# A change to a kernel

A Trainium2 kernel in raw Bass. Each change is traced through the code before it is run; then its result is given, and at the end why.

## The inputs

From the reference program:

~~~python
kernel_name = 'mk_conv_seq_d4_conv_nhwc768_r4_a6371a'
~~~

The reference program's inputs, by name, type and shape:

~~~text
x: float32 [4, 16, 16, 192]
L0_conv_norm1_g: float32 [192]
L0_conv_norm1_b: float32 [192]
L0_conv_qkv_w: float32 [192, 576]
L0_conv_qkv_b: float32 [576]
L0_conv_proj_w: float32 [192, 192]
L0_conv_proj_b: float32 [192]
L0_conv_rel_pos_h: float32 [27, 16]
L0_conv_rel_pos_w: float32 [27, 16]
L0_conv_norm2_g: float32 [192]
L0_conv_norm2_b: float32 [192]
L0_conv_mlp_w1: float32 [192, 768]
L0_conv_mlp_b1: float32 [768]
L0_conv_mlp_w2: float32 [768, 192]
L0_conv_mlp_b2: float32 [192]
L1_conv_wq: float32 [192, 576]
L1_conv_bq: float32 [576]
L1_conv_wk: float32 [192, 576]
L1_conv_bk: float32 [576]
L1_conv_wv: float32 [192, 576]
L1_conv_bv: float32 [576]
L1_conv_rel_pos_0: float32 [31, 48]
L1_conv_rel_pos_1: float32 [31, 48]
L1_conv_wo: float32 [576, 192]
L1_conv_bo: float32 [192]
L1_conv_ln1_scale: float32 [192]
L1_conv_ln1_offset: float32 [192]
L1_conv_ln2_scale: float32 [192]
L1_conv_ln2_offset: float32 [192]
L1_conv_w1: float32 [192, 768]
L1_conv_b1: float32 [768]
L1_conv_w2: float32 [768, 192]
L1_conv_b2: float32 [192]
L2_conv_g1: float32 [192]
L2_conv_beta1: float32 [192]
L2_conv_w_qkv: float32 [192, 576]
L2_conv_b_qkv: float32 [576]
L2_conv_w_proj: float32 [192, 192]
L2_conv_b_proj: float32 [192]
L2_conv_rel_pos_h: float32 [27, 16]
L2_conv_rel_pos_w: float32 [27, 16]
L2_conv_g2: float32 [192]
L2_conv_beta2: float32 [192]
L2_conv_w_fc1: float32 [192, 768]
L2_conv_b_fc1: float32 [768]
L2_conv_w_fc2: float32 [768, 192]
L2_conv_b_fc2: float32 [192]
L3_conv_w1: float32 [2, 8, 24, 24]
L3_conv_b1: float32 [2, 8, 24]
L3_conv_w2: float32 [2, 8, 24, 24]
L3_conv_b2: float32 [2, 8, 24]
~~~

## The kernel

This version passes the check below. Parts that the changes do not touch are left out, as marked.

~~~python
from contextlib import ExitStack
import numpy as np
import concourse.bass as bass
from concourse import mybir
F32 = mybir.dt.float32
F32R = mybir.dt.float32r
ALU = mybir.AluOpType
ACT = mybir.ActivationFunctionType
AX = mybir.AxisListType
NB, IMG, C = 4, 16, 192
TOK = IMG * IMG
NT = NB * TOK
TILES = NT // 128
CK = C // 2
HEADS, HALF = 12, 6
FF = 4 * C
FM = FF // 128
BIG = 2.0 ** 100
EDGE = 14
INNER = EDGE * EDGE
HALF_IN = INNER // 2
RIGHT = IMG * (IMG - EDGE)
BORDER = IMG * IMG - INNER
EDGES = 2 * BORDER
FIRST_EDGE = NB * INNER
PAD_KEYS = INNER - (IMG - EDGE) ** 2
FIRST_PAD = FIRST_EDGE + EDGES
PROBS = 2 * FIRST_EDGE + 2 * EDGES + 4 * EDGES
# ... lines 29 to 37 stand in the diff
        self.pads = IMG % window != 0
        self.dim = HEADS * head_dim
        self.scale = head_dim ** -0.5
        self.per_chunk = CK // head_dim
        self.chunks = HEADS // self.per_chunk
# ... lines 43 to 45 left out
        self.ones = slice(16, 17) if head_dim == 16 else slice(0, 33, 32)
# ... lines 47 to 114 left out
        for i, (_, _, window) in enumerate(border()):
# ... lines 116 to 124 left out
    at = FIRST_EDGE + k * (EDGES + PAD_KEYS)
    return slice(at, at + EDGES)
def inner_keys(b, part=None):
    if part is None:
        return slice(b * INNER, (b + 1) * INNER)
    return slice(b * INNER + part * HALF_IN, b * INNER + (part + 1) * HALF_IN)
def pad_keys_of(pc):
    half = PAD_KEYS // 2
    return slice(FIRST_PAD + pc * half, FIRST_PAD + (pc + 1) * half)
def fourier():
    pos = np.arange(IMG)
    h, w, kh, kw = np.meshgrid(pos, pos, pos, np.arange(FREQ), indexing="ij")
    ang = 2 * np.pi * ((h * kh + w * kw) % IMG) / IMG
    cos, sin = np.cos(ang).reshape(TOK, MODES) / IMG, np.sin(ang).reshape(TOK, MODES) / IMG
    weight = np.tile(np.where((np.arange(FREQ) == 0) | (np.arange(FREQ) == FREQ - 1), 1.0, 2.0), IMG)
# ... lines 140 to 147 stand in the diff
        self.base = [sum(per_layer[:i]) for i in range(len(per_layer) + 1)]
        self.step = step
    def at(self, layer, i):
        return self.sem, self.step * (self.base[layer] + i + 1)
SLOTS = max(L.ring for L in LAYERS)
MAX_BANK, TR_BANK, O_BANK = (0, 1), 5, (6, 7)
def alternate(main, extra):
    taken = 0
    for i, step in enumerate(main):
# ... lines 157 to 176 left out
def windowed_attention(L):
# ... lines 178 to 190 left out
    for h in range(HEADS):
        first = h - L.pv_heads
# ... lines 193 to 225 left out
def whole_attention(L):
# ... lines 227 to 246 left out
    for h in range(0, HEADS, 2):
# ... lines 248 to 254 left out
        first = 1 if h else 4
# ... lines 256 to 258 left out
        for step, filled in alternate(main, fill):
# ... lines 260 to 276 left out
    for step in steps:
# ... lines 278 to 284 left out
def attention_steps(L):
# ... lines 286 to 300 left out
    out += [("down", t, 0, 4 + t % 4) for t in range(4)]
    banks = (2, 3, 0, 1, 2, 3)
    out += [(step, m, 1, banks[m]) for m in range(FM) for step in ("up_hi", "up_lo", "up", "gelu")]
    down = [("down", t, 0, 4 + t % 4) for t in range(4, TILES)]
# ... lines 305 to 312 stand in the diff
        if step[0] == "max" and not L.pads:
            banks[step[:3]] = MAX_BANK[(L.max_units * step[1] + step[2]) % 2]
        elif step[0] == "maxT" and not L.pads:
            banks[step[:3]] = TR_BANK
        elif step[0] in ("max", "maxT"):
# ... lines 318 to 323 left out
        for step, i, u, bank in attention_steps(L):
# ... lines 325 to 331 left out
def _build(nc, ctx, io, out):
    def sb(where, name, shape, dt=F32):
        return where.enter_context(nc.sbuf_tensor(name, shape, dt))
    def count(name, per_layer, step=1):
        return Count(nc, ctx, name, per_layer, step)
    X = sb(ctx, "X", [128, TILES, C])
# ... lines 338 to 344 left out
    STAT = sb(ctx, "STAT", [128, TILES, 6])
    MV = sb(ctx, "MV", [128, TILES, 2])
# ... lines 347 to 352 left out
    WQKV = sb(ctx, "WQKV", [128, 2, 3 * max(L.dim for L in LAYERS)])
    COL = [sb(ctx, f"COL{L.index}", [128, 8 + 2 * L.chunks + FM]) for L in LAYERS]
    SKB = [sb(ctx, f"SKB{L.index}", [CK, L.chunks]) for L in LAYERS]
    VB = [sb(ctx, f"VB{L.index}", [128, L.dim]) for L in LAYERS]
    B2 = [sb(ctx, f"B2_{L.index}", [128, C]) for L in LAYERS]
    RB = [sb(ctx, f"RB{L.index}", [CK, 2, L.rel, L.per_chunk]) for L in LAYERS]
    PS = ctx.enter_context(nc.psum_tensor("PS", [128, 8, 512], F32))
    mem = []
    for L in LAYERS:
# ... lines 362 to 406 left out
        m["W2"] = sb(frame, f"W2_{n}", [128, FM, C])
        with ExitStack() as shared:
            m["W1R"] = sb(shared, f"W1R{n}", [128, 2, FF])
        m["XLO"] = sb(frame, f"XLO{n}", [128, NT], F32R)
        m["XF"] = sb(frame, f"XF{n}", [128, 2, 512])
        frame.close()
        mem.append(m)
# ... lines 414 to 429 stand in the diff
        return [f(L) for L in LAYERS] + [0]
    dve_step = ctx.enter_context(nc.semaphore("dve_step"))
    x_in = [count(f"x_in{half}", [1, 0, 0, 0], 16) for half in range(2)]
    warm_tile = count("warm_tile", [1, 0, 0, 0])
# ... lines 434 to 440 left out
    spectral_in = count("spectral_in", [0, 0, 0, 5], 16)
# ... lines 442 to 461 left out
    two = per(lambda L: 2 * L.chunks)
# ... lines 463 to 468 left out
    both = per(lambda L: 0 if L.pads else L.chunks)
    rel_psum, rel_hi_done, rel_done = (count(x, both) for x in ("rel_psum", "rel_hi_done", "rel_done"))
    one = per(lambda L: L.chunks)
# ... lines 472 to 484 left out
    pv_done = count("pv_done", per(lambda L: HEADS // L.pv_heads * L.pv_steps))
    o_copied = count("o_copied", per(lambda L: 2 * L.groups - 2))
    one_group = per(lambda L: L.groups - 1)
    sums_inv = count("sums_inv", per(lambda L: 2 * L.groups - 2 if L.pads else 0))
    o_done = count("o_done", per(lambda L: 2 * L.groups - 2))
    o_last = count("o_last", [2, 2, 2, 0])
    proj_psum = count("proj_psum", [TILES] * 3 + [0])
    x_mid = count("x_mid", [TILES] * 3 + [0])
    x_biased = count("x_biased", [2] * 3 + [0])
    up_psum = count("up_psum", [2 * FM] * 3 + [0])
# ... lines 495 to 511 stand in the diff
        return max_row_in[h % 2].at(L.index, (h // 2 + 1) * L.max_dmas - 1)
    def chunk_read(L, c, part):
        return [aug_at(L, h, part) for h in range(c * L.per_chunk, (c + 1) * L.per_chunk)]
    def values(L, t, h):
# ... lines 516 to 529 left out
    def by_window(ap, b=NB):
        first = b * INNER
# ... lines 532 to 552 left out
        src = PS[0:rows, bank, :].rearrange("r (x b y) -> r b y x", b=NB, x=8)
# ... lines 554 to 563 left out
    def _(sp):
# ... lines 565 to 567 left out
        sp.dma_start(IDN[:, :], io["idn"]).then_inc(idn_in.sem, 16)
        for dst, src in ((EPS[:, :], io["eps"]), (COL[0][:, :], io["col0"])):
            sp.dma_start(dst, src).then_inc(first_in.sem, 16)
        def load_wqkv(n):
            rows = CK if LAYERS[n].pads else 128
            sp.dma_start(WQKV[0:rows, :, 0:3 * LAYERS[n].dim], io[f"wqkv{n}"]).then_inc(wqkv_in.sem, 16)
        def load_constants(L):
            n, m = L.index, mem[L.index]
            rows = L.rows - L.rel_row
            sp.dma_start(m["KC"], io[f"kc{n}"]).then_inc(masks_in.sem, 16)
            if L.pads:
                sp.dma_start(m["QM"], io["qm"]).then_inc(masks_in.sem, 16)
# ... lines 580 to 594 left out
        def load_proj(n):
            sp.dma_start(mem[n]["WP"][:, :, :], io[f"wp{n}"]).then_inc(wp_in.sem, 16)
        def load_columns(n):
            for dst, src in ((RB[n][:, :, :, :], io[f"rb{n}"]), (VB[n][:, :], io[f"vb{n}"].partition_broadcast(128)),
                             (B2[n][:, :], io[f"b2_{n}"].partition_broadcast(128)),
                             (COL[n][:, :], io[f"col{n}"]))[:3 if n == 0 else 4]:
                sp.dma_start(dst, src).then_inc(const_in.sem, 16)
# ... lines 602 to 605 left out
        for L, step, h, u, bank in all_steps():
            n, m = L.index, mem[L.index]
            if step == "aug":
# ... lines 609 to 619 left out
                for dst, src in moves:
                    sp.dma_start(raw(dst), raw(src)).then_inc(aug_in["q"][s].sem, 16)
# ... lines 622 to 627 left out
                for dst, src in moves:
                    sp.dma_start(raw(dst), raw(src)).then_inc(aug_in["k"][s].sem, 16)
# ... lines 630 to 634 left out
                else:
                    sp.wait_ge(*rel_done.at(n, 2 * (c // 2) + 1))
                    moves = []
                    for tile, row in ((0, 2 * hd), (1, L.rel_row)):
                        for axis in range(2):
                            first = (2 * axis + c % 2) * 2 * L.win + i
                            moves.append((m["QA"][row + axis * L.win:row + (axis + 1) * L.win, tile, s, :],
                                          m["REL"][first:first + 2 * L.win - 1:L.per_chunk, tile, :]))
                for dst, src in moves:
                    sp.dma_start(raw(dst), raw(src)).then_inc(aug_in["rel"][s].sem, 16)
            elif step == "maxT" and L.pads:
                s, p = h % L.ring, h % 2
                row = m["QA"][L.max_row:L.rows, 0, s, :]
                sp.wait_ge(*maxT_done.at(n, h))
                for dst, src in ((row[:, 0:FIRST_EDGE], m["NR"][0:4 * NB, p, 0:HALF_IN]),
                                 (row[:, FIRST_EDGE:], m["NR"][4 * NB:, p, :])):
                    sp.dma_start(raw(dst), raw(src)).then_inc(max_row_in[p].sem, 16)
            elif step == "weights":
# ... lines 653 to 655 left out
                sp.dma_start(m["W1R"][:, :, :], io[f"w1_{n}"]).then_inc(mlp_in.sem, 16)
                sp.dma_start(m["W2"][:, :, :], io[f"w2_{n}"]).then_inc(mlp_in.sem, 16)
            elif step == "proj" and h == 0 and u == 0:
                if n + 1 < len(LAYERS):
                    sp.wait_ge(*k_done.at(n, 2 * L.chunks - 1))
                    load_wqkv(n + 1)
# ... lines 662 to 670 stand in the diff
                    load_constants(LAYERS[n + 1])
            elif step == "down" and h == TILES - 1 and n + 1 < len(LAYERS):
                sp.wait_ge(*x_end.at(n, TILES - 1))
                load_proj(n + 1)
        for half in range(2):
            t = TILES // 2
            sp.wait_ge(*y_done.at(3, (half + 1) * t - 1))
            sp.dma_start(out[half * t * 128:(half + 1) * t * 128, :].rearrange("(t p) c -> p t c", p=128),
                         Y[:, half * t:(half + 1) * t, :]).then_inc(y_out.sem, 16)
        sp.wait_ge(*y_out.at(3, 1))
    @block.gpsimd
    def _(pool):
        def prepare(L):
            n, m = L.index, mem[L.index]
            if n:
                pool.wait_ge(*x_mid.at(n - 1, TILES - 1))
# ... lines 687 to 691 left out
        def ones_of(L):
            m = mem[L.index]
            v = m["V"][:, :, 0:HEADS * L.vcol].rearrange("p t (h d) -> p t h d", h=HEADS)
            for t in range(L.vtiles):
# ... lines 696 to 699 left out
                ins = nc.gpsimd.memset(v[:, t, :, L.ones], 1.0)
            ins.then_inc(v_ones.sem, 1)
# ... lines 702 to 710 left out
        for L, step, i, u, bank in all_steps():
            n, m = L.index, mem[L.index]
            if step in ("q", "k") and u == 1 and not (L.pads and (step == "q" or i == 0)):
# ... lines 714 to 726 left out
                nc.gpsimd.tensor_tensor(part[:, 2 if L.pads else 1, :], whole, part[:, 0, :].bitcast(F32),
                                        ALU.subtract).then_inc(lo_done.sem, 1)
            elif step == "turn" and i == 0 and L.pads:
                pool.wait_ge(*xt_done.at(n, 2 * u + 1))
                for k in range(2):
                    for dst, src in zip(by_window(m["XP"][:, k, :]), by_place(image(XT[:, k, :]))):
                        ins = nc.gpsimd.tensor_copy(dst[:, 2 * u:2 * u + 2], src[:, 2 * u:2 * u + 2])
                ins.then_inc(xp_done.sem, 1)
# ... lines 735 to 745 left out
            elif step == "divide" and L.pads:
                for k in range(2):
                    pool.wait_ge(*sums_inv.at(n, 2 * i + k))
                    o = m["OT"][:, i, k * 512:(k + 1) * 512]
                    nc.gpsimd.tensor_tensor(o, OS[:, k, :], o, ALU.mult).then_inc(o_done.sem, 1)
            elif step == "ln" and i == 1:
                if n and u == 0:
                    pool.wait_ge(*columns_at(n))
                pool.wait_ge(*xn_done.at(n, TILES + 4 * u + 3))
                for t in range(4 * u, 4 * u + 4):
                    ins = nc.gpsimd.tensor_tensor(X[:, t, :], X[:, t, :], B2[n][:, :], ALU.add)
                ins.then_inc(x_biased.sem, 1)
# ... lines 758 to 774 stand in the diff
        nc.scalar.activation(WARM[:, :], EPS[:, :], ACT.Sqrt)
        for L, step, i, u, bank in all_steps():
            n, m = L.index, mem[L.index]
            if step == "ln":
                s, tiles = i, slice(4 * u, 4 * u + 4)
                e = 1 if L.eps == 1e-6 else 0
                act.wait_ge(*mean_var.at(n, 2 * s + u))
                nc.scalar.activation(STD[:, tiles], MV[:, tiles, 1], ACT.Sqrt, bias=EPS[:, e:e + 1])\
# ... lines 783 to 785 left out
            elif step == "turn":
# ... lines 787 to 792 left out
                for k in range(2):
                    act.wait_ge(*xt_psum.at(n, 4 * s + 2 * u + k))
                    nc.scalar.activation(x[:, k, u * 512:(u + 1) * 512], PS[0:rows, bank + k, :], ACT.Identity,
                                         scale=g[:, k:k + 1], bias=g[:, 2 + k:3 + k]).then_inc(xt_done.sem, 1)
                if parts:
# ... lines 798 to 802 left out
                    nc.scalar.activation(full[:, 0, :], PS[:, bank, :], ACT.Identity,
                                         scale=g[:, 0:1], bias=g[:, 2:3]).then_inc(x_full.sem, 1)
                    nc.scalar.activation(full[64:128, 1, :], PS[64:128, bank + 1, :], ACT.Identity,
                                         scale=g[64:128, 1:2], bias=g[64:128, 3:4]).then_inc(x_full.sem, 1)
            elif step in ("q", "k"):
# ... lines 808 to 815 left out
                dst = (q_of(L, i) if step == "q" else m["k"])[:, u * 512:(u + 1) * 512]
# ... lines 817 to 819 left out
                else:
# ... lines 821 to 827 left out
                    for dst, src in pieces:
                        ins = nc.scalar.activation(dst, src, ACT.Identity, bias=SKB[n][:, i:i + 1], scale=L.scale)
                    ins.then_inc(k_done.sem, 1)
            elif step == "rel":
# ... lines 832 to 835 left out
                for dst, src in rel_views(L, m, step, u, bank, 0):
                    ins = nc.scalar.activation(dst, src, ACT.Copy)
                ins.then_inc(rel_hi_done.sem, 1)
            elif step in ("rh", "rw"):
# ... lines 840 to 843 left out
                for dst, src in rel_views(L, m, step, u, bank, 0):
                    ins = nc.scalar.activation(dst, src, ACT.Copy)
                ins.then_inc((rh_hi_done if step == "rh" else rw_hi_done).sem, 1)
            elif step == "scores":
# ... lines 848 to 850 left out
                if L.pads:
# ... lines 852 to 855 left out
                    size, at, wide = ((HALF_IN, 2 * k * INNER, 2 * INNER) if k < 4 else
                                      (EDGES, 2 * FIRST_EDGE, 2 * EDGES) if k == 4 else
                                      (L.pc, 2 * FIRST_EDGE + 2 * EDGES, 4 * EDGES))
                    dst, src = m["PT"][0:size, h % 4, at:at + wide], PS[0:size, bank, 0:wide]
                else:
                    if h >= 2:
                        act.wait_ge(*pv_done.at(n, L.pv_steps * (h // 2 - 1) + 2 * (k // 2) + 1))
                    dst, src = m["PT"][:, h % 2, k % 2, (k // 2) * 512:(k // 2 + 1) * 512], PS[:, bank, :]
                act.wait_ge(*scores_psum.at(n, j))
                nc.scalar.activation(dst, src, ACT.Exp).then_inc(probs_done.sem, 1)
# ... lines 866 to 869 left out
            elif step == "copy_o":
# ... lines 871 to 875 left out
                for k in range(2):
# ... lines 877 to 880 left out
                    for dst, src in pieces:
                        ins = nc.scalar.activation(dst, src, ACT.Copy)
                    ins.then_inc(o_copied.sem, 1)
            elif step == "gelu":
                j = FM * u + i
                act.wait_ge(*up_psum.at(n, j))
# ... lines 887 to 904 stand in the diff
        def link(ins):
            steps[0] += 1
            ins.then_inc(dve_step, 1)
            dve.wait_ge(dve_step, steps[0])
        def low_tokens(L, s, u):
            n, m = L.index, mem[L.index]
            cols, low = slice(u * 512, (u + 1) * 512), slice(64, 128)
            full, rest = (m["XF"], m["XLO"]) if s else (m["XFA"], m["XLA"])
            parts = [(rest[:, cols], full[:, 0, :], XR[:, 0, cols]),
                     (XR[low, 1, cols], full[low, 1, :], XR[low, 1, cols])]
            for k, (lo, x, hi) in enumerate(parts):
                dve.wait_ge(*x_full.at(n, half_at(L, s, u) + k))
                nc.vector.tensor_tensor(lo, x, raw(hi), ALU.subtract).then_inc(xlo_done.sem, 1)
        nc.vector.memset(mem[0]["OT"][:, 0, 0:128], 1.0).then_inc(warm_tile.sem, 1)
        for L, step, i, u, bank in all_steps():
            n, m = L.index, mem[L.index]
            if step == "ln":
# ... lines 922 to 924 left out
                for t in tiles:
                    if s == 1:
                        dve.wait_ge(*x_mid.at(n, t))
                    elif n:
                        dve.wait_ge(*x_end.at(n - 1, t))
                    ins = nc.vector.bn_stats(STAT[:, t, :], X[:, t, :])
                link(ins)
                for t in tiles:
                    ins = nc.vector.bn_aggr(MV[:, t, :], STAT[:, t, :])
                ins.then_inc(mean_var.sem, 1)
# ... lines 935 to 941 left out
                if 2 * n + s:
                    last = 4 * s + 2 * u + 1 - 4
                    dve.wait_ge(*(xt_psum.at(n, last) if s else xt_psum.at(n - 1, last + 8)))
                for t in tiles:
                    nc.vector.tensor_scalar(XN[:, t, :], X[:, t, :], MV[:, t, 0:1], RSTD[:, t:t + 1],
                                            ALU.subtract, ALU.mult).then_inc(xn_done.sem, 1)
# ... lines 948 to 951 left out
            elif step == "wsplit":
# ... lines 953 to 960 left out
                nc.vector.tensor_tensor(low, raw_w, raw(high), ALU.subtract).then_inc(wq_lo.sem, 1)
            elif step == "v":
# ... lines 963 to 975 left out
                ins.then_inc(v_done.sem, 1)
            elif step == "q" and i == 0 and u == 0:
                dve.wait_ge(*(columns_at(n) if n else first_in.at(0, 1)))
                nc.vector.tensor_scalar(SKB[n][:, :], COL[n][0:CK, 8 + L.chunks:8 + 2 * L.chunks], L.scale,
                                        None, ALU.mult).then_inc(skb_done.sem, 1)
# ... lines 981 to 1010 left out
            elif step in ("rh", "rw", "rel"):
# ... lines 1012 to 1016 left out
                ins.then_inc(done.sem, 1)
            elif step == "max":
# ... lines 1019 to 1028 left out
                nc.vector.tensor_reduce(dst, src, AX.X, ALU.max, negate=True).then_inc(max_done.sem, 1)
                if u == L.max_units - 1:
# ... lines 1031 to 1039 left out
                    for full, hi, lo in parts:
                        ins = nc.vector.tensor_copy(hi, full)
                    ins.then_inc(max_hi.sem, 1)
                    dve.wait_ge(*max_hi.at(n, h))
                    for full, hi, lo in parts:
                        ins = nc.vector.tensor_tensor(lo, full, hi.bitcast(F32), ALU.subtract)
                    ins.then_inc(max_lo.sem, 1)
# ... lines 1047 to 1053 left out
            elif step == "inverse":
# ... lines 1055 to 1060 left out
                inv = m["SUMS"][:, u, 0:16]
# ... lines 1062 to 1066 left out
                else:
                    link(back)
                    nc.vector.tensor_tensor(turned, OS[:, u, :], turned, ALU.mult).then_inc(o_done.sem, 1)
            elif step == "norm":
# ... lines 1071 to 1074 left out
                inv = m["SUMS"][:, 0, i * 16:(i + 1) * 16] if L.pads else m["SUMS"][:, i, 0:16]
# ... lines 1076 to 1082 left out
                for dst, src, by in pieces:
                    ins = nc.vector.tensor_tensor(dst, src, by, ALU.mult)
                ins.then_inc(o_last.sem, 1)
            elif step == "proj" and u == 1:
                dve.wait_ge(*proj_psum.at(n, i))
                nc.vector.tensor_tensor(X[:, i, :], X[:, i, :], PS[:, bank, 0:C], ALU.add).then_inc(x_mid.sem, 1)
            elif step == "down":
                if i % 4 == 0:
# ... lines 1091 to 1122 stand in the diff
        def claim(bank, event):
            if bank in free_by:
                pe.wait_ge(*free_by[bank])
            free_by[bank] = event
        def mm(dst, lhsT, rhs, start, stop, loose=False):
            return nc.tensor.matmul(dst, lhsT, rhs, start=start, stop=stop, skip_group_check=loose)
        def five(dst, high, low, cols, rest, begun=False, tokens_first=False):
            pairs = [(XR[:, 0, cols], high[:, 0, :]), (XR[:, 0, cols], low[:, 0, :]), (rest[:, cols], high[:, 0, :]),
                     (XR[:, 1, cols], high[:, 1, :]), (XR[:, 1, cols], low[:, 1, :])]
            for k, (x, w) in enumerate(pairs):
                if k >= 2 or not begun:
                    last = mm(dst, *((x, w) if tokens_first else (w, x)), k == 0, k == 4)
            return last
        pe.wait_ge(*warm_tile.at(0, 0))
        for _ in range(18):
            mm(PS[:, 7, 0:128], mem[0]["OT"][:, 0, 0:128], mem[0]["OT"][:, 0, 0:128], True, True)
        pe.wait_ge(*idn_in.at(0, 0))
        for L, step, i, u, bank in all_steps():
            n, m, D = L.index, mem[L.index], L.dim
            if step == "turn":
                s = i
                for k in range(2):
                    claim(bank + k, x_full.at(n, half_at(L, s, u) + k) if in_parts(L, s) else xt_done.at(n, 2 * u + k))
                    for t in range(4):
                        if in_parts(L, s):
                            pe.wait_ge(*xn_done.at(n, TILES * s + 4 * u + t))
                            for row, ch in ((0, slice(0, 128)),) if k == 0 else ((0, slice(128, C)), (64, slice(128, C))):
                                last = mm(PS[row:row + ch.stop - ch.start, bank + k, t * 128:(t + 1) * 128],
                                          XN[:, 4 * u + t, ch], IDN[:, :], True, True)
                            continue
                        pe.wait_ge(*xn_done.at(n, TILES * s + 4 * u + t))
                        last = nc.tensor.transpose(PS[0:CK, bank + k, t * 128:(t + 1) * 128],
                                                   XN[:, 4 * u + t, k * CK:(k + 1) * CK], IDN[:, :])
                    last.then_inc(xt_psum.sem, 1)
            elif step == "v":
                t, rows = i, v_rows(L, i)
                pe.wait_ge(*(xp_done.at(n, 1) if L.pads else xt_done.at(n, 2 * (t // 4) + 1)))
                wide = min(D, 288)
                if not L.pads:
# ... lines 1162 to 1165 left out
                    for g in range(D // wide):
                        claim(bank + g, v_done.at(n, t))
                        part = slice(g * wide, (g + 1) * wide)
                        last = five(PS[0:rows, bank + g, 0:wide], high[:, :, part], low[:, :, part],
                                    slice(t * 128, (t + 1) * 128), m["XLA"], tokens_first=True)
                    last.then_inc(v_psum.sem, 1)
# ... lines 1172 to 1181 left out
                last.then_inc(v_psum.sem, 1)
# ... lines 1183 to 1305 left out
            elif step == "pv":
# ... lines 1307 to 1332 left out
                else:
# ... lines 1334 to 1336 left out
                    for e in range(2):
# ... lines 1338 to 1341 left out
                        for pc in range(2):
                            at = 2 * FIRST_EDGE + 2 * EDGES + (2 * pc + e) * EDGES
                            for h in pair:
                                last = mm(o[h, e][:, 2 * INNER:], m["BV"][:, h, :],
                                          m["PT"][0:L.pc, h % 4, at:at + EDGES], False, pc == 1, True)
                last.then_inc(pv_done.sem, 1)
            elif step == "proj":
# ... lines 1349 to 1355 left out
                for g in groups:
                    last = mm(PS[:, bank, 0:C], m["OT"][:, g, t * 128:(t + 1) * 128], m["WP"][:, g, :],
                              g == 0, g == L.groups - 1)
                if u:
                    last.then_inc(proj_psum.sem, 1)
            elif step == "up_hi":
# ... lines 1362 to 1366 left out
                ff, cols = slice(i * 128, (i + 1) * 128), slice(u * 512, (u + 1) * 512)
# ... lines 1368 to 1371 left out
            elif step == "up_lo":
                ff, cols = slice(i * 128, (i + 1) * 128), slice(u * 512, (u + 1) * 512)
                pe.wait_ge(*xlo_done.at(n, half_at(L, 1, u)))
                mm(PS[:, bank, :], m["W1"][:, 0, 0, ff], m["XLO"][:, cols], False, False)
            elif step == "up":
                ff, cols = slice(i * 128, (i + 1) * 128), slice(u * 512, (u + 1) * 512)
                pe.wait_ge(*xlo_done.at(n, half_at(L, 1, u) + 1))
                mm(PS[:, bank, :], m["W1"][:, 0, 1, ff], XR[:, 1, cols], False, False)
                mm(PS[:, bank, :], m["W1"][:, 1, 1, ff], XR[:, 1, cols], False, True).then_inc(up_psum.sem, 1)
            elif step == "down":
                t = i
                pe.wait_ge(*gelu_done.at(n, FM * (t // 4 + 1) - 1))
                claim(bank, x_end.at(n, t))
                for g in range(FM):
# ... lines 1386 to 1428 stand in the diff
    def cols(v, parts):
        return v.reshape(-1, parts).T
    def rows(w, parts):
        return w.reshape(-1, parts, w.shape[-1]).transpose(1, 0, 2)
    def twice_last(v):
        return np.concatenate([v, v[128:]])
    names = [("L0_conv_", "norm1_g norm1_b norm2_g norm2_b rel_pos_h rel_pos_w proj_w proj_b "
                          "mlp_w1 mlp_b1 mlp_w2 mlp_b2"),
             ("L1_conv_", "ln1_scale ln1_offset ln2_scale ln2_offset rel_pos_0 rel_pos_1 wo bo w1 b1 w2 b2"),
             ("L2_conv_", "g1 beta1 g2 beta2 rel_pos_h rel_pos_w w_proj b_proj w_fc1 b_fc1 w_fc2 b_fc2")]
    arrays = {"x": f("x").reshape(NT, C)}
    for L, (prefix, keys) in zip(LAYERS, names):
        n = L.index
        g1, o1, g2, o2, rh, rw, wp, bp, w1, b1, w2, b2 = (f(prefix + k) for k in keys.split())
# ... lines 1443 to 1450 left out
        col = np.zeros((128, 8 + 2 * L.chunks + FM), np.float32)
        at = 0
# ... lines 1453 to 1458 left out
        for row, first, end in L.spans:
            place[:, row:row + end - first] = heads[:, first:end]
        place[0, L.sum_row, 0] = bp
        rb = np.zeros((L.hd, L.per_chunk, 2, L.rel, L.per_chunk), np.float32)
# ... lines 1463 to 1465 left out
        arrays |= {f"col{n}": col, f"wqkv{n}": rows(wqkv, CK) if L.pads else rows(twice_last(wqkv), 128), f"wp{n}": place.reshape(128, L.groups, C),
                   f"rb{n}": rb.reshape(CK, 2, L.rel, L.per_chunk), f"w1_{n}": rows(twice_last(w1), 128),
                   f"w2_{n}": rows(w2, 128), f"vb{n}": bqkv[2 * L.dim:], f"b2_{n}": b2,
                   f"kc{n}": key_constants(L)}
# ... lines 1470 to 1485 stand in the diff
    from concourse.bass_utils import run_bass_kernel_spmd as _run
    nc = _bacc.Bacc("TRN2", target_bir_lowering=False, num_devices=1)
    arrays = _pack(inputs)
    io = {k: nc.dram_tensor(f"in_{k}", v.shape, F32, kind="ExternalInput").ap() for k, v in arrays.items()}
    out = nc.dram_tensor("out_y", (NT, C), F32, kind="ExternalOutput").ap()
    build(nc, io, out)
    r = _run(nc, [{f"in_{k}": v for k, v in arrays.items()}], core_ids=[0])
    return r.results[0]["out_y"].reshape(NB, IMG, IMG, C)
~~~

## The check

Each version is built for the chip and then run in the instruction-level simulator with its race detector on. The run must end, and the outputs must be finite and agree with the reference within bounds. A version can fail by a data race, a semaphore race, a deadlock, NaN or inf, wrong values, a read of memory that it has not written, or a refusal by the build. The simulator fills memory that was never written with NaN and refuses most reads of bytes that still belong to an earlier tile. The race detector takes semaphore waits and drains, with what follows from them, as order. Queue order serves between TensorE's matmuls and transposes, except in the row-tile case below; on another engine it does not order a compute instruction's write after an earlier compute instruction's read, whatever the distance. It also counts as data races, when nothing orders them, two engines on one PSUM bank and 32-partition quadrant, reads included; two matmuls from different row tiles of one tiling mode into one bank and quadrant; and two Pool instructions in which different Q7 cores both read or both write the same 16 partitions, the cores being counted from each operand's start partition. A wait on an engine's compute instruction covers its earlier compute instructions. Most reads of SBUF or PSUM bytes last written under another tensor's name are refused, padding included.

## Change 1, to the kernel above

~~~diff
--- before.py
+++ after.py
@@ -29,9 +29,12 @@
 WINDOWS = 6
 FREQ = IMG // 2 + 1
 MODES = IMG * FREQ
-MT = MODES // 2
+MAIN = 128
+LEFT = MODES - MAIN
 NBLK, BS = 8, C // 8
 SHRINK = 0.01
+PIECE = 2 * BS
+PIECES = C // PIECE
 class Layer:
     def __init__(self, index, head_dim, window, eps, gelu):
         self.index, self.hd, self.win, self.eps, self.gelu = index, head_dim, window, eps, gelu
@@ -140,8 +143,15 @@
     fwd = np.concatenate([cos, -sin], 1)
     inv = np.stack([(cos * weight).T, (-sin * weight).T])
     fwd = fwd.reshape(2, 128, 2 * MODES).transpose(1, 0, 2)
-    inv = inv.reshape(2, 2, MT, TOK).transpose(2, 1, 0, 3)
-    return np.ascontiguousarray(fwd, np.float32), np.ascontiguousarray(inv, np.float32)
+    left = np.zeros((2, 2, LEFT, 2, NB, TOK), np.float32)
+    for b in range(NB):
+        left[:, b // 2, :, b % 2, b] = inv[:, MAIN:]
+    inv = inv[:, :MAIN].transpose(1, 0, 2)
+    return (np.ascontiguousarray(fwd, np.float32), np.ascontiguousarray(inv, np.float32),
+            left.reshape(2 * NB * LEFT, NB, TOK))
+def piece_columns(c):
+    first = min(c * PIECE, C - 64)
+    return first, c * PIECE - first
 class Count:
     def __init__(self, nc, ctx, name, per_layer, step=1):
         self.sem = ctx.enter_context(nc.semaphore(name))
@@ -305,8 +315,17 @@
     if n + 1 < len(LAYERS):
         out += [("next_ln", 0, 0, 0), *down[:3], ("next_turn", 0, 0, 0), down[3], ("next_ln", 0, 1, 0)]
     else:
-        out += down
+        out += spectral_steps(down)
     return out
+def spectral_steps(down):
+    out = [("fwd", b, j, 2 * b + j) for b in range(2) for j in range(2)]
+    out += down[:2] + [("s1", c, 0, c) for c in range(PIECES)] + down[2:]
+    out += [("fwd", 2, j, 4 + j) for j in range(2)] + [("s2", 0, 0, 0), ("s2", 1, 1, 1)]
+    out += [("fwd", 3, j, 6 + j) for j in range(2)] + [("inv", 0, 0, 2), ("inv", 1, 0, 3)]
+    out += [("s1", c, 1, 4 + c) for c in range(PIECES)] + [("inv", 2, 0, 0), ("inv", 3, 0, 1)]
+    out += [("s2", NB, 2, 4), ("s2", 2, 3, 5), ("s2", 3, 4, 6)]
+    out += [("inv", t, 1, bank) for t, bank in enumerate((2, 3, 0, 1))]
+    return out + [("inv", t, u, bank) for t, bank in ((4, 7), (5, 4), (6, 5), (7, 6)) for u in range(2)]
 def max_banks(L):
     banks, turn = {}, 0
     for step in attention_steps(L):
@@ -414,16 +433,16 @@
     spectral = ExitStack()
     spectral.enter_context(nc.sbuf_tensor("under_mlp", [128, 13000], F32))
     FW = sb(spectral, "FW", [128, 2, 2 * MODES])
-    GI = sb(spectral, "GI", [MT, 2, 2, TOK])
-    WS = sb(spectral, "WS", [CK, 2, 2, 2, CK])
-    W1N = sb(spectral, "W1N", [CK, 2, CK])
-    W2S = sb(spectral, "W2S", [CK, 2, 2, 2, CK])
-    SB1 = sb(spectral, "SB1", [CK, 2, 2])
-    SB2 = sb(spectral, "SB2", [MT, 2, 2, CK])
-    XF = sb(spectral, "XF", [CK, 2, 2, NB * MODES])
-    O1 = sb(spectral, "O1", [CK, 2, 2, NB * MODES])
-    O2 = sb(spectral, "O2", [MT, 2, NB, 2, 2, CK])
-    SH = sb(spectral, "SH", [MT, 2, 2, 2 * C])
+    GI = sb(spectral, "GI", [MAIN, 2, TOK])
+    GL = sb(spectral, "GL", [2 * NB * LEFT, NB, TOK])
+    WS = sb(spectral, "WS", [128, PIECES, 128 + 2 * PIECE])
+    SB1 = sb(spectral, "SB1", [128, PIECES])
+    LAM = sb(spectral, "LAM", [128, 1])
+    XF = sb(spectral, "XF", [128, PIECES, 2, MODES, 2])
+    O1 = sb(spectral, "O1", [128, PIECES, 2, MODES, 2])
+    SH = sb(spectral, "SH", [128, 2, 2 * C])
+    O2 = sb(spectral, "O2", [MAIN, NB, 2 * C])
+    OL = sb(spectral, "OL", [2 * NB * LEFT, C])
     Y = sb(spectral, "Y", [128, TILES, C])
     spectral.close()
     def per(f):
@@ -495,17 +514,22 @@
     gelu_done = count("gelu_done", [2 * FM] * 3 + [0])
     down_psum = count("down_psum", [TILES] * 3 + [0])
     x_end = count("x_end", [TILES] * 3 + [0])
-    w_prep = count("w_prep", [0, 0, 0, 3])
-    fwd_psum, fwd_done = count("fwd_psum", [0, 0, 0, 8]), count("fwd_done", [0, 0, 0, 4])
-    fwd_done_odd = count("fwd_done_odd", [0, 0, 0, 4])
-    s1_psum, s1_done = count("s1_psum", [0, 0, 0, 8]), count("s1_done", [0, 0, 0, 8])
-    s2_psum, s2_biased = count("s2_psum", [0, 0, 0, 8]), count("s2_biased", [0, 0, 0, 8])
-    s2_clamped, s2_done = count("s2_clamped", [0, 0, 0, 8]), count("s2_done", [0, 0, 0, 8])
+    w_negated, lam_set = count("w_negated", [0, 0, 0, 1]), count("lam_set", [0, 0, 0, 1])
+    fwd_psum = count("fwd_psum", [0, 0, 0, 2 * NB])
+    fwd_even, fwd_odd = count("fwd_even", [0, 0, 0, NB]), count("fwd_odd", [0, 0, 0, NB])
+    s1_psum = count("s1_psum", [0, 0, 0, 2 * PIECES])
+    s1_even, s1_odd = count("s1_even", [0, 0, 0, PIECES]), count("s1_odd", [0, 0, 0, PIECES])
+    s2_psum, s2_over = count("s2_psum", [0, 0, 0, NB + 1]), count("s2_over", [0, 0, 0, NB + 1])
+    s2_done = count("s2_done", [0, 0, 0, NB + 1])
     inv_psum = count("inv_psum", [0, 0, 0, TILES])
     y_done = count("y_done", [0, 0, 0, TILES])
     y_out = count("y_out", [0, 0, 0, 2], 16)
     def aug_at(L, h, part):
         return aug_in[part][h % L.ring].at(L.index, (h // L.ring + 1) * L.aug_dmas[part] - 1)
+    def fwd_at(b, j):
+        return (fwd_odd if j else fwd_even).at(3, b)
+    def s1_at(c, half):
+        return (s1_odd if c % 2 else s1_even).at(3, PIECES // 2 * half + c // 2)
     def columns_at(n):
         return const_in.at(n, 3 if n else 2)
     def max_row_at(L, h):
@@ -662,9 +686,8 @@
             elif step == "ln" and h == 1 and u == 1:
                 sp.wait_ge(*x_mid.at(n, TILES - 1))
                 if n + 1 == len(LAYERS):
-                    for dst, src in ((FW[:, :, :], io["fwd"]), (GI[:, :, :, :], io["inv"]),
-                                     (WS[:, :, :, :, :], io["ws"]), (SB1[:, :, :], io["sb1"]),
-                                     (SB2[:, :, :, :], io["sb2"].partition_broadcast(MT))):
+                    for dst, src in ((FW[:, :, :], io["fwd"]), (GI[:, :, :], io["inv"]),
+                                     (GL[:, :, :], io["left"]), (WS[:, :, :], io["ws"]), (SB1[:, :], io["sb1"])):
                         sp.dma_start(dst, src).then_inc(spectral_in.sem, 16)
                 else:
                     load_columns(n + 1)
@@ -758,17 +781,14 @@
             elif step == "down" and i == 0 and n + 1 < len(LAYERS):
                 prepare(LAYERS[n + 1])
                 ones_of(LAYERS[n + 1])
-        pool.wait_ge(*spectral_in.at(3, 4))
-        nc.gpsimd.tensor_scalar(W1N[:, :, :], WS[:, 0, :, 1, :], -1.0, None, ALU.mult).then_inc(w_prep.sem, 1)
-        nc.gpsimd.tensor_copy(W2S[:, :, 0, :, :], WS[:, 1, :, :, :])
-        nc.gpsimd.tensor_copy(W2S[:, :, 1, 1, :], WS[:, 1, :, 0, :]).then_inc(w_prep.sem, 1)
-        nc.gpsimd.tensor_scalar(W2S[:, :, 1, 0, :], WS[:, 1, :, 1, :], -1.0, None, ALU.mult).then_inc(w_prep.sem, 1)
-        for u in range(8):
-            pool.wait_ge(*s2_biased.at(3, u))
-            if u >= 2:
-                pool.wait_ge(*s2_done.at(3, u - 2))
-            nc.gpsimd.tensor_scalar(SH[:, 1, u % 2, :], SH[:, 0, u % 2, :], SHRINK, -SHRINK, ALU.min, ALU.max)\
-                .then_inc(s2_clamped.sem, 1)
+            elif step == "down" and i == 0:
+                pool.wait_ge(*spectral_in.at(3, 4))
+                pool.wait_ge(*x_biased.at(n, 1))
+                nc.gpsimd.memset(LAM[:, :], -SHRINK).then_inc(lam_set.sem, 1)
+                pool.wait_ge(*lam_set.at(3, 0))
+                for cols in (slice(0, 64), slice(128, 128 + PIECE)):
+                    ins = nc.gpsimd.tensor_scalar(WS[64:128, :, cols], WS[64:128, :, cols], -1.0, None, ALU.mult)
+                ins.then_inc(w_negated.sem, 1)
     @block.scalar
     def _(act):
         act.wait_ge(*first_in.at(0, 1))
@@ -887,18 +907,24 @@
                 b1 = 8 + 2 * L.chunks + i
                 nc.scalar.activation(m["HT"][:, i, u * 512:(u + 1) * 512], PS[:, bank, :], L.gelu,
                                      bias=COL[n][:, b1:b1 + 1]).then_inc(gelu_done.sem, 1)
-        act.wait_ge(*spectral_in.at(3, 4))
-        for u in range(0, 8, 2):
-            b, cc = divmod(u, 2)
-            act.wait_ge(*fwd_psum.at(3, u))
-            nc.scalar.activation(XF[:, cc, :, b * MODES:(b + 1) * MODES],
-                                 PS[0:CK, u, 0:2 * MODES].rearrange("p (r m) -> p r m", r=2), ACT.Copy)\
-                .then_inc(fwd_done.sem, 1)
-        for u in range(8):
-            cc, r, half = u // 4, u // 2 % 2, u % 2
-            act.wait_ge(*s1_psum.at(3, u))
-            nc.scalar.activation(O1[:, cc, r, half * 2 * MODES:(half + 1) * 2 * MODES], PS[0:CK, u, 0:2 * MODES],
-                                 ACT.Relu, bias=SB1[:, cc, r:r + 1]).then_inc(s1_done.sem, 1)
+            elif step == "fwd" and u == 0:
+                act.wait_ge(*fwd_psum.at(3, 2 * i))
+                nc.scalar.activation(XF[:, 0:2, i // 2, :, i % 2],
+                                     PS[:, bank, 0:2 * MODES].rearrange("p (c m) -> p c m", c=2), ACT.Copy)\
+                    .then_inc(fwd_even.sem, 1)
+            elif step == "s1" and i % 2 == 0:
+                act.wait_ge(*s1_psum.at(3, PIECES * u + i))
+                nc.scalar.activation(O1[:, i, u, :, :].rearrange("p m b -> p (m b)"), PS[:, bank, 0:2 * MODES],
+                                     ACT.Relu, bias=SB1[:, i:i + 1]).then_inc(s1_even.sem, 1)
+            elif step == "s2":
+                wide = C if i == NB else 2 * C
+                act.wait_ge(*s2_psum.at(3, u))
+                if u == 0:
+                    act.wait_ge(*w_negated.at(3, 0))
+                elif u >= 2:
+                    act.wait_ge(*s2_done.at(3, u - 2))
+                nc.scalar.activation(SH[:, u % 2, 0:wide], PS[:, bank, 0:wide], ACT.Relu, bias=LAM[:, 0:1])\
+                    .then_inc(s2_over.sem, 1)
     @block.vector
     def _(dve):
         steps = [0]
@@ -1091,32 +1117,25 @@
                     dve.wait_ge(*x_biased.at(n, i // 4))
                 dve.wait_ge(*down_psum.at(n, i))
                 nc.vector.tensor_tensor(X[:, i, :], X[:, i, :], PS[:, bank, 0:C], ALU.add).then_inc(x_end.sem, 1)
-        for u in range(1, 8, 2):
-            b, cc = divmod(u, 2)
-            dve.wait_ge(*fwd_psum.at(3, u))
-            nc.vector.tensor_copy(XF[:, cc, :, b * MODES:(b + 1) * MODES],
-                                  PS[0:CK, u, 0:2 * MODES].rearrange("p (r m) -> p r m", r=2))\
-                .then_inc(fwd_done_odd.sem, 1)
-        def shrink(u):
-            b, mt = divmod(u, 2)
-            dve.wait_ge(*s2_clamped.at(3, u))
-            view = "p (c r k) -> p r c k"
-            nc.vector.tensor_tensor(O2[:, mt, b, :, :, :], SH[:, 0, u % 2, :].rearrange(view, c=2, r=2),
-                                    SH[:, 1, u % 2, :].rearrange(view, c=2, r=2), ALU.subtract)\
-                .then_inc(s2_done.sem, 1)
-        for u in range(8):
-            dve.wait_ge(*s2_psum.at(3, u))
-            if u >= 2:
-                dve.wait_ge(*s2_done.at(3, u - 2))
-            nc.vector.tensor_tensor(SH[:, 0, u % 2, :], PS[0:MT, u, 0:2 * C],
-                                    SB2[:, :, :, :].rearrange("p a b c -> p (a b c)"), ALU.add)\
-                .then_inc(s2_biased.sem, 1)
-            if u:
-                shrink(u - 1)
-        shrink(7)
-        for t in range(TILES):
-            dve.wait_ge(*inv_psum.at(3, t))
-            nc.vector.tensor_tensor(Y[:, t, :], X[:, t, :], PS[:, t, 0:C], ALU.add).then_inc(y_done.sem, 1)
+            elif step == "fwd" and u == 1:
+                dve.wait_ge(*fwd_psum.at(3, 2 * i + 1))
+                nc.vector.tensor_copy(XF[:, 2:4, i // 2, :, i % 2],
+                                      PS[:, bank, 0:2 * MODES].rearrange("p (c m) -> p c m", c=2))\
+                    .then_inc(fwd_odd.sem, 1)
+            elif step == "s1" and i % 2:
+                if i + u == 1:
+                    dve.wait_ge(*spectral_in.at(3, 4))
+                dve.wait_ge(*s1_psum.at(3, PIECES * u + i))
+                nc.vector.tensor_scalar(O1[:, i, u, :, :].rearrange("p m b -> p (m b)"), PS[:, bank, 0:2 * MODES],
+                                        SB1[:, i:i + 1], 0.0, ALU.add, ALU.max).then_inc(s1_odd.sem, 1)
+            elif step == "s2":
+                dve.wait_ge(*s2_over.at(3, u))
+                dst, wide = (OL[:, :], C) if i == NB else (O2[:, i, :], 2 * C)
+                nc.vector.scalar_tensor_tensor(dst, PS[:, bank, 0:wide], SHRINK, SH[:, u % 2, 0:wide], ALU.add, ALU.min)\
+                    .then_inc(s2_done.sem, 1)
+            elif step == "inv" and u:
+                dve.wait_ge(*inv_psum.at(3, i))
+                nc.vector.tensor_tensor(Y[:, i, :], X[:, i, :], PS[:, bank, 0:C], ALU.add).then_inc(y_done.sem, 1)
     @block.tensor
     def _(pe):
         free_by = {}
@@ -1386,43 +1405,53 @@
                     last = mm(PS[:, bank, 0:C], m["HT"][:, g, t * 128:(t + 1) * 128], m["W2"][:, g, :],
                               g == 0, g == FM - 1)
                 last.then_inc(down_psum.sem, 1)
-        pe.wait_ge(*spectral_in.at(3, 4))
-        pe.wait_ge(*x_end.at(2, TILES - 1))
-        for bank in range(8):
-            claim(bank, x_end.at(2, TILES - 1))
-        for u in range(8):
-            b, cc = divmod(u, 2)
-            for kt in range(2):
-                last = mm(PS[0:CK, u, 0:2 * MODES], X[:, 2 * b + kt, cc * CK:(cc + 1) * CK], FW[:, kt, :],
-                          kt == 0, kt == 1)
-            last.then_inc(fwd_psum.sem, 1)
-        pe.wait_ge(*fwd_done.at(3, 3))
-        pe.wait_ge(*fwd_done_odd.at(3, 3))
-        pe.wait_ge(*w_prep.at(3, 2))
-        for u in range(8):
-            cc, r, half = u // 4, u // 2 % 2, u % 2
-            cols = slice(half * 2 * MODES, (half + 1) * 2 * MODES)
-            own, other = (WS[:, 0, cc, 0, :], W1N[:, cc, :] if r == 0 else WS[:, 0, cc, 1, :])
-            mm(PS[0:CK, u, 0:2 * MODES], own, XF[:, cc, r, cols], True, False)
-            mm(PS[0:CK, u, 0:2 * MODES], other, XF[:, cc, 1 - r, cols], False, True).then_inc(s1_psum.sem, 1)
-        pe.wait_ge(*s1_done.at(3, 7))
-        for u in range(8):
-            b, mt = divmod(u, 2)
-            for cc in range(2):
-                for r in range(2):
-                    m0 = b * MODES + mt * MT
-                    last = mm(PS[0:MT, u, cc * C:(cc + 1) * C], O1[:, cc, r, m0:m0 + MT],
-                              W2S[:, cc, r, :, :], r == 0, r == 1)
-            last.then_inc(s2_psum.sem, 1)
-        for t in range(TILES):
-            b, half = divmod(t, 2)
-            pe.wait_ge(*s2_done.at(3, 2 * b + 1))
-            pe.wait_ge(*s2_biased.at(3, 7))
-            for i in range(4):
-                mt, r = divmod(i, 2)
-                last = mm(PS[:, t, 0:C], GI[:, mt, r, half * 128:(half + 1) * 128],
-                          O2[:, mt, b, r, :, :], i == 0, i == 3)
-            last.then_inc(inv_psum.sem, 1)
+            elif step == "fwd":
+                if i + u == 0:
+                    pe.wait_ge(*spectral_in.at(3, 4))
+                pe.wait_ge(*x_end.at(n, 2 * i + 1))
+                claim(bank, fwd_at(i, u))
+                for k in range(2):
+                    first, _ = piece_columns(2 * u + k)
+                    for kt in range(2):
+                        for r in range(2):
+                            last = mm(PS[64 * r:64 * r + 64, bank, k * MODES:(k + 1) * MODES],
+                                      X[:, 2 * i + kt, first:first + 64], FW[:, kt, r * MODES:(r + 1) * MODES],
+                                      kt == 0, kt == 1, True)
+                last.then_inc(fwd_psum.sem, 1)
+            elif step == "s1":
+                if i == 0:
+                    for j in range(2):
+                        pe.wait_ge(*fwd_at(2 * u + 1, j))
+                    pe.wait_ge(*w_negated.at(3, 0))
+                claim(bank, s1_at(i, u))
+                mm(PS[:, bank, 0:2 * MODES], WS[:, i, 0:128], XF[:, i, u, :, :].rearrange("p m b -> p (m b)"), True, True)\
+                    .then_inc(s1_psum.sem, 1)
+            elif step == "s2":
+                claim(bank, s2_done.at(3, u))
+                for c in range(PIECES):
+                    pe.wait_ge(*s1_at(c, 1 if i == NB else i // 2))
+                    if i < NB:
+                        last = mm(PS[:, bank, c * 2 * PIECE:(c + 1) * 2 * PIECE],
+                                  O1[:, c, i // 2, 0:MAIN, i % 2], WS[:, c, 128:], True, True)
+                        continue
+                    for r in range(2):
+                        for half in range(2):
+                            row, modes = 64 * r + 32 * half, O1[:, c, half, MAIN:, :].rearrange("p m b -> p (m b)")
+                            last = mm(PS[row:row + 32, bank, c * PIECE:(c + 1) * PIECE], modes,
+                                      WS[:, c, 128 + r * PIECE:128 + (r + 1) * PIECE], True, True, True)
+                last.then_inc(s2_psum.sem, 1)
+            elif step == "inv":
+                b, half = divmod(i, 2)
+                cols = slice(half * 128, (half + 1) * 128)
+                if u == 0:
+                    pe.wait_ge(*s2_done.at(3, b if b < 2 else b + 1))
+                    claim(bank, y_done.at(3, i))
+                    for r in range(2):
+                        mm(PS[:, bank, 0:C], GI[:, r, cols],
+                           O2[:, b, :].rearrange("p (c r k) -> p c r k", c=PIECES, r=2)[:, :, r, :], r == 0, False)
+                else:
+                    pe.wait_ge(*s2_done.at(3, 2))
+                    mm(PS[:, bank, 0:C], GL[:, b, cols], OL[:, :], False, True).then_inc(inv_psum.sem, 1)
 def _pack(inputs):
     def f(name):
         return np.asarray(inputs[name])
@@ -1470,16 +1499,24 @@
     arrays["qm"] = query_masks()
     arrays["idn"] = np.eye(128, dtype=np.float32)
     arrays["eps"] = np.tile(np.array([1e-5, 1e-6], np.float32), (128, 1))
-    arrays["fwd"], arrays["inv"] = fourier()
-    per = CK // BS
-    ws = np.zeros((per, BS, 2, 2, 2, per, BS), np.float32)
-    for layer, name in enumerate(("w1", "w2")):
-        w = f("L3_conv_" + name).reshape(2, 2, per, BS, BS)
-        for i in range(per):
-            ws[i, :, layer, :, :, i] = w[:, :, i].transpose(2, 1, 0, 3)
-    arrays["ws"] = ws.reshape(CK, 2, 2, 2, CK)
-    arrays["sb1"] = f("L3_conv_b1").reshape(2, 2, CK).transpose(2, 1, 0)
-    arrays["sb2"] = f("L3_conv_b2").reshape(2, 2, CK).transpose(1, 0, 2)
+    arrays["fwd"], arrays["inv"], arrays["left"] = fourier()
+    ws = np.zeros((2, 64, PIECES, 128 + 2 * PIECE), np.float32)
+    sb1 = np.zeros((2, 64, PIECES), np.float32)
+    w1, w2 = (f("L3_conv_" + name).reshape(2, PIECES, 2, BS, BS) for name in ("w1", "w2"))
+    b1, b2 = (f("L3_conv_" + name).reshape(2, PIECES, PIECE) for name in ("b1", "b2"))
+    for c in range(PIECES):
+        _, row = piece_columns(c)
+        for r in range(2):
+            sb1[r, row:row + PIECE, c] = b1[r, c]
+            for to in range(2):
+                for k in range(2):
+                    at, col = row + k * BS, 128 + to * PIECE + k * BS
+                    ws[r, at:at + BS, c, 64 * to + at:64 * to + at + BS] = w1[r ^ to, c, k]
+                    ws[r, at:at + BS, c, col:col + BS] = w2[r ^ to, c, k]
+        one = 0 if row else PIECE
+        sb1[0, one, c] = 1
+        ws[0, one, c, 128:] = b2[:, c].reshape(-1)
+    arrays["ws"], arrays["sb1"] = ws.reshape(128, PIECES, -1), sb1.reshape(128, PIECES)
     return {k: np.ascontiguousarray(v) for k, v in arrays.items()}
 def kernel(**inputs):
     import concourse.bacc as _bacc
~~~

### Trace

**Step 1, hunks in order.**
- Constants: MT goes; MAIN=128, LEFT=16, PIECE=48, PIECES=4.
- `fourier`: the inverse splits into `inv` and `left`; `piece_columns` is new.
- Steps: `spectral_steps` interleaves fwd/s1/s2/inv with down 4..7.
- SBUF: GL, LAM, OL are new; GI, WS, SB1, XF, O1, SH, O2 get new shapes; W1N, W2S, SB2 go.
- Semaphores: w_negated, lam_set, fwd_even/odd, s1_even/odd, s2_over, plus helpers `fwd_at`, `s1_at`.
- SP loads five spectral arrays. Pool negates WS and sets LAM.
- ACT, DVE and PE take the spectral steps inside the loop. `_pack` builds ws and sb1 anew.

**Step 2, host layout.** `left` is (2,2,16,2,4,256). `left[:, b // 2, :, b % 2, b]` leaves (2,16,256), which equals `inv[:, MAIN:]`. The row order is r, half, mode, b%2, with 2·2·16·2=128 rows. GI is (128,2,256), WS (128,4,224), SB1 (128,4); all match their `sb` shapes. `piece_columns` gives (0,0), (48,0), (96,0), (128,16); the last slice ends at 192, inside X.

**Step 3, is the algebra the same?** Input part r and output part `to` use `w1[r ^ to]`. Only r=1, to=0 needs a minus sign. Pool negates `WS[64:128, :, 0:64]` and `[..., 128:176]`, exactly those blocks in both layers. The second bias rides on row `one`: 48 for c<3, 0 for c=3. Its column in the first weights is zero and `sb1[0, one, c] = 1`, so O1 there is relu(1)=1, and `ws[0, one, c, 128:]` holds b2 in (r,k) order. That row lies below partition 64 and is not negated. Unused XF rows hold finite channel data times zero.

The shrink is min(x+0.01, relu(x−0.01)). For x=0.5 it gives 0.49; for x=0, min(0.01,0)=0; for x=−0.5, −0.49. This is soft shrinkage.

**Step 4, fwd on PE.** b=0, j=0, bank 0: for k, kt, r the output is `PS[64*r:64*r+64, bank, k*144:...]`, with K=128 and M=64. Does the start for r=1 clear r=0's partial sum? The Trainium skill's PSUM page says `first_mm` clears the bank over the quadrants written; r=0 has quadrants 0,1 and r=1 has 2,3. For k=1 the starts clear bits of k=0, whose sums are complete by then, and the data stay. All use the one full-height row tile, so the row-tile clause is not met. The column total is 288, under 512.

**Step 5, bank hand-over.**
- Up half 1 leaves banks 0..3; fwd 0,1 claim them. The claims in `up_hi` are in left-out lines.
- s1 u=0 on banks 0..3 waits `fwd_at(0,0)`, (0,1), (1,0), (1,1).
- fwd 2 on banks 4,5 waits x_end 4,5; fwd 3 on banks 6,7 waits x_end 6,7.
- s2 0,1 on banks 0,1 wait s1 c0,c1; inv 0,1 on banks 2,3 wait s1 c2,c3.
- s1 u=1 on banks 4..7 waits fwd 2 and 3. inv 2,3 on banks 0,1 wait s2_done 0,1.
- s2 NB,2,3 on banks 4,5,6 wait s1 c0..c2 of half 1.
- inv 4..7 on banks 7,4,5,6 wait s1 c3 and s2_done 2,3,4.

Can ACT and DVE meet in one bank during s2? ACT reads and increments s2_over; DVE has `dve.wait_ge(*s2_over.at(3, u))`. They are serial, and s2_done, which frees the bank, follows both.

**Step 6, open inv sums.** inv 0 u=0 starts bank 2 and inv 0 u=1 adds with start False later. Between them only banks 4..7, 0, 1, 3 get starts, so bank 2 keeps its bits. Bank 3 is likewise; bank 0's start at inv 2 follows s2 0, and only banks 1,4,5,6 come before its u=1. The last four tiles run both halves back to back.

**Step 7, counts.** fwd_psum is issued as 2b+j: ACT waits 2i, DVE 2i+1. s1_psum is 4u+i, up to 7. `s1_at(3,1)` is index 2+1=3, the last of four. s2 u runs 0..4 with images 0,1,NB,2,3; inv waits `b if b < 2 else b + 1`, giving 0,1,3,4, and u=1 waits 2. y_done and inv_psum both run 0..7. Each semaphore has one incrementing engine. spectral_in is five DMAs and is waited at 80.

**Step 8, cycle?** Every engine walks the same list, and each wait of the spectral steps points to the same step's predecessor or an earlier step. Pool at down 0 waits spectral_in, issued by SP at ln 1,1 after x_mid. ACT at s2 u=2 waits s2_done 0, an earlier DVE step. No cycle appears.

**Step 9, RAW without a direct wait.** ACT's s1 reads SB1 with no wait on spectral_in; PE waited both spectral_in and w_negated before s1_psum. ACT reads LAM after w_negated, on Pool's last instruction, which covers the memset. s1 reads both images of XF after `fwd_at(2 * u + 1, j)` for both engines. DVE's inv reads X, which it wrote itself; PE's fwd 3 waited x_end 7 before any closing inv_psum. SH slot reuse is held by `s2_done.at(3, u - 2)`.

**Step 10, Pool cores.** The memset of LAM puts partitions 64..79 on core 4, while tensor_scalar from 64 puts them on core 0. The GPSIMD page says consecutive Pool instructions are no barrier between cores. `pool.wait_ge(*lam_set.at(3, 0))` separates these two, and the wait on x_biased separates the earlier Pool X work. The two negations share a core map and touch separate columns.

**Step 11, memory under another name.** Spectral buffers begin after `under_mlp`, 52000 bytes. XF, O1, SH, O2, Y are written while down 4..7 may still read HT and W2. Visible or implied MLP pieces (W1, W2, HT, XLO, XF) come to about 12400 floats, within 13000, but lines 362 to 406 are left out. Attention buffers above are finished: PE's fwd waits spectral_in, which follows the last x_mid. The new total, about 98.6 KB, is below the old one. XF, O1, SH, O2, OL are filled before each read: s2 NB writes all four row groups 0,32,64,96 by 192 columns.

**Step 12, operand legality.** `scalar_tensor_tensor` has one PSUM input and one in SBUF. PSUM is written by matmuls only. GpSimd touches SBUF alone. The M=32 outputs start at 0/32/64/96, which the TensorE page lists as column-tile positions. The strided lhsT of O1 has K=128, M=128, step 2.

**Step 13, weighing.** No fault was found. The riskiest new access is XF/O1 written while the MLP still runs; `under_mlp` at 13000 floats closes it, with the frame's layout partly unseen. Next is the open inv sum in banks 2,3,0,1, closed by the bank list in `spectral_steps`. The forecast is a pass.

Verdict before the run: it passes the check (chance of passing: 83 in 100).

### Result

The version passed the check. It also gave the right result on a Trainium2 chip.

## Why change 1 passed

A near version failed with a data race:

~~~text
RaceCondition: Serialization hazard (Pool instruction with Q7 core 4 reading SBUF partitions 64-79 then Pool instruction with Q7 core 0 reading SBUF partitions 64-79): the earlier instruction is Pool instruction #164 and engine Pool is only synchronized with Pool instructions through #156 when the current instruction issues; two Q7 cores both reading, or both writing, the same 16 SBUF partitions at the same time can corrupt data and hang the Pool engine (seen on trn2 hardware). Make the Pool engine wait for the earlier instruction's completion before it issues the current one.
Earlier instruction:
[cut]
~~~

From that version to this one:

~~~diff
--- before.py
+++ after.py
@@ -515,5 +515,5 @@
     down_psum = count("down_psum", [TILES] * 3 + [0])
     x_end = count("x_end", [TILES] * 3 + [0])
-    w_negated = count("w_negated", [0, 0, 0, 1])
+    w_negated, lam_set = count("w_negated", [0, 0, 0, 1]), count("lam_set", [0, 0, 0, 1])
     fwd_psum = count("fwd_psum", [0, 0, 0, 2 * NB])
     fwd_even, fwd_odd = count("fwd_even", [0, 0, 0, NB]), count("fwd_odd", [0, 0, 0, NB])
@@ -784,5 +784,7 @@
             elif step == "down" and i == 0:
                 pool.wait_ge(*spectral_in.at(3, 4))
-                nc.gpsimd.memset(LAM[:, :], -SHRINK)
+                pool.wait_ge(*x_biased.at(n, 1))
+                nc.gpsimd.memset(LAM[:, :], -SHRINK).then_inc(lam_set.sem, 1)
+                pool.wait_ge(*lam_set.at(3, 0))
                 for cols in (slice(0, 64), slice(128, 128 + PIECE)):
                     ins = nc.gpsimd.tensor_scalar(WS[64:128, :, cols], WS[64:128, :, cols], -1.0, None, ALU.mult)
~~~

The easiest place to break is Pool's block at `down`, `i == 0` of the last attention layer. `WS[64:128, :, cols]` starts at partition 64, so Q7 core 0 takes partitions 64-79. Pool's work just before it starts at partition 0 and gives those partitions to core 4: the adds `X[:, t, :]` plus `B2[n][:, :]`, and the memset of `LAM[:, :]`.

The rule comes from the check and the message: two cores reading, or both writing, the same 16 partitions must be separated by a completion wait or an explicit drain. The GPSIMD page of the Trainium skill adds that consecutive Pool instructions are no barrier between cores.

The near version lacked both waits. Its message reports a read by core 4, then by core 0, with Pool synchronized only through #156 while the earlier instruction was #164. A memset reads nothing, so #164 is likely one of the X/B2 adds and the later one a negation. `pool.wait_ge(*x_biased.at(n, 1))` waits for those adds. `pool.wait_ge(*lam_set.at(3, 0))` orders the memset's write before the negations' writes; since a wait on an engine's compute instruction covers its earlier compute instructions, it would by the check's rule also cover the adds. Either wait alone: not run.

The removed Pool tail started its operands at partition 0, so it had no such clash with those adds.

The trace in hindsight. Step 10 decided it: it named core 4 against core 0 and both waits, before the near version's message was shown. Step 11 is false in "XF, O1, SH, O2, Y are written while down 4..7 may still read HT and W2". `spectral_steps` puts `down[2:]` (tiles 6 and 7) before the first `s2` and `inv`, so SH, O2 and Y follow all downs in PE order; only early XF and the first O1 half can overlap. The sums in that step recount: 24653 floats, 98612 bytes. Step 13 ranked XF/O1 riskiest, whereas the near version broke at the Pool pair. Left-out lines carried part of steps 5 and 11; the pass settles, in the simulator, the bank claims and the memory under the MLP.

To carry over. When a Pool instruction's operands start at another partition than those of the Pool instructions before it, map each operand's partitions to cores from its own start, and look for a completion wait or an explicit drain covering every earlier Pool read or write of the same partitions.
